# A change to a kernel

A Trainium2 kernel in Tile. Each change is traced through the code before it is run; then its result is given, and at the end why.

## The inputs

The reference program's inputs, by name, type and shape:

~~~text
x: float32 [3125, 256]
src: int32 [50000]
dst: int32 [50000]
edge_attr_64: float32 [50000, 64]
edge_weight: float32 [50000]
L0_gnn_W: float32 [256, 256]
L0_gnn_att_src: float32 [8, 32]
L0_gnn_att_dst: float32 [8, 32]
L0_gnn_bias: float32 [256]
L0_gnn_ln_w: float32 [256]
L0_gnn_ln_b: float32 [256]
L0_ffn_router_w: float32 [8, 256]
L0_ffn_w1: float32 [8, 256, 256]
L0_ffn_b1: float32 [8, 256]
L0_ffn_w2: float32 [8, 256, 256]
L0_ffn_b2: float32 [8, 256]
L1_gnn_W1: float32 [256, 576]
L1_gnn_b1: float32 [256]
L1_gnn_W2: float32 [256, 256]
L1_gnn_b2: float32 [256]
L1_gnn_W_ih: float32 [768, 256]
L1_gnn_b_ih: float32 [768]
L1_gnn_W_hh: float32 [768, 256]
L1_gnn_b_hh: float32 [768]
L1_ffn_router_w: float32 [32, 256]
L1_ffn_router_b: float32 [32]
L1_ffn_W1: float32 [32, 256, 64]
L1_ffn_b1: float32 [32, 64]
L1_ffn_W2: float32 [32, 64, 256]
L1_ffn_b2: float32 [32, 256]
L2_gnn_weight: float32 [256, 256]
L2_gnn_bias: float32 [256]
L2_ffn_Wr: float32 [256, 8]
L2_ffn_br: float32 [8]
L2_ffn_W1: float32 [8, 256, 256]
L2_ffn_b1: float32 [8, 256]
L2_ffn_g1: float32 [8, 256]
L2_ffn_be1: float32 [8, 256]
L2_ffn_m1: float32 [8, 256]
L2_ffn_v1: float32 [8, 256]
L2_ffn_W2: float32 [8, 256, 256]
L2_ffn_b2: float32 [8, 256]
L2_ffn_g2: float32 [8, 256]
L2_ffn_be2: float32 [8, 256]
L2_ffn_m2: float32 [8, 256]
L2_ffn_v2: float32 [8, 256]
L2_ffn_Wo: float32 [8, 256, 256]
L2_ffn_bo: float32 [8, 256]
L3_gnn_c1_w1: float32 [256, 256]
L3_gnn_c1_b1: float32 [256]
L3_gnn_c1_w2: float32 [256, 256]
L3_gnn_c1_b2: float32 [256]
L3_gnn_c1_g: float32 [256]
L3_gnn_c1_b: float32 [256]
L3_gnn_bn1_g: float32 [256]
L3_gnn_bn1_b: float32 [256]
L3_gnn_c2_w1: float32 [256, 256]
L3_gnn_c2_b1: float32 [256]
L3_gnn_c2_w2: float32 [256, 256]
L3_gnn_c2_b2: float32 [256]
L3_gnn_c2_g: float32 [256]
L3_gnn_c2_b: float32 [256]
L3_gnn_bn2_g: float32 [256]
L3_gnn_bn2_b: float32 [256]
L3_ffn_gate_w: float32 [256, 16]
L3_ffn_gate_b: float32 [16]
L3_ffn_w1: float32 [16, 256, 512]
L3_ffn_b1: float32 [16, 512]
L3_ffn_w2: float32 [16, 512, 256]
L3_ffn_b2: float32 [16, 256]
L3_ffn_gamma: float32 [256]
L3_ffn_beta: float32 [256]
~~~

## The kernel

This version passes the check below. Parts that the changes do not touch are left out, as marked.

~~~python
from contextlib import ExitStack, contextmanager, nullcontext
import concourse.bass as bass
import concourse.tile as tile
from concourse import bass_isa, mybir
from concourse._compat import with_exitstack
from concourse.masks import make_identity
F32 = mybir.dt.float32
BF16 = mybir.dt.bfloat16
I32 = mybir.dt.int32
U32 = mybir.dt.uint32
AF = mybir.ActivationFunctionType
OP = mybir.AluOpType
AX = mybir.AxisListType
PSUM = bass.MemoryType.PSUM
P = 128
N = 3125
D = 256
E = 50000
NT = 25
NR = NT * P
LAST = N - (NT - 1) * P
G = 8
NG = 49
NE = NG * G * P
ET = NG * G
K = 2
TR = NR + P
W = D + 8
HEADS = 8
BLOCKS = [(s, min(512, NR - s)) for s in range(0, NR, 512)]
# ... lines 31 to 33 left out
GF = 14
def tiles(k, n, T):
    return (k * N - n) // T + n
SLOTS = max(T * tiles(k, n, T) for k, n, T in ((2, 8, 256), (1, 32, 128), (2, 16, 256)))
# ... lines 38 to 40 left out
W_FIRST = [max(0, int(_edge(t, -1) // P)) for t in range(NT)]
W_LAST = [min(ET - 1, int(-(-_edge(t + 1, 1) // P)) - 1) for t in range(NT)]
W_LAST[NT - 1] = ET - 1
WIN = [[t for t in range(NT) if W_FIRST[t] <= i <= W_LAST[t]] for i in range(ET)]
BT = 18
# ... lines 46 to 51 left out
B_FULL = [int(_count(t, -1) // P) for t in range(NT)]
RUNS = []
for _i in range(ET):
    if RUNS and WIN[_i] == RUNS[-1][2]:
        RUNS[-1][1] = _i + 1
    else:
        RUNS.append([_i, _i + 1, WIN[_i]])
# ... lines 59 to 61 left out
def gnn_ffn_kernel(ctx: ExitStack, tc: tile.TileContext, I: dict, out: bass.AP):
    nc = tc.nc
    V, S, PE = nc.vector, nc.scalar, nc.tensor
# ... lines 65 to 74 stand in the diff
    iota32 = const.tile([P, 32], F32, name="iota32")
    nc.gpsimd.iota(iota32, pattern=[[1, 32]], base=0, channel_multiplier=0,
                   allow_small_or_imprecise_dtypes=True)
    ones1 = const.tile([1, P], F32, name="ones1")
    V.memset(ones1, 1.0)
    zero = const.tile([P, W], F32, name="zero")
    V.memset(zero, 0.0)
    x = const.tile([P, NT, D], F32, name="x")
# ... lines 83 to 96 stand in the diff
    nc.gpsimd.iota(iota256, pattern=[[1, 2 * P]], base=0, channel_multiplier=0,
                   allow_small_or_imprecise_dtypes=True)
    node_id = const.tile([P, NT], F32, name="node_id")
    nc.gpsimd.iota(node_id, pattern=[[P, NT]], base=0, channel_multiplier=1,
                   allow_small_or_imprecise_dtypes=True)
    iota1 = const.tile([P, P], F32, name="iota1")
    nc.gpsimd.iota(iota1, pattern=[[1, P]], base=1, channel_multiplier=0, allow_small_or_imprecise_dtypes=True)
    valid = const.tile([P, NT], F32, name="valid")
    V.tensor_scalar(valid, node_id, N - 0.5, None, op0=OP.is_lt)
    upper = const.tile([P, P], F32, name="upper")
    V.memset(upper, 1.0)
    nc.gpsimd.affine_select(out=upper, in_=upper, compare_op=OP.is_gt, fill=0.0, base=0,
# ... lines 109 to 116 stand in the diff
    sloc = const.tile([P, ET], F32, name="sloc")
# ... lines 118 to 123 stand in the diff
        V.tensor_tensor(dloc, colf["dst"], dloc, op=OP.subtract)
        V.tensor_tensor(wid, dloc, wid, op=OP.is_lt)
        V.scalar_tensor_tensor(wid, dloc, 0.0, wid, op0=OP.is_ge, op1=OP.mult)
        ok = p.tile([P, 1], F32, name="win_ok")
        V.tensor_reduce(ok, wid, AX.X, OP.min)
        col1 = p.tile([P, 1], F32, name="win_1")
        V.memset(col1, 1.0)
        pt = ps.tile([1, 1], F32, name="win_p")
        PE.matmul(pt, ok, col1, start=True, stop=True)
        okf = p.tile([1, 1], F32, name="win_f")
        V.tensor_scalar(okf, pt, P - 0.5, None, op0=OP.is_gt)
        V.tensor_scalar(stile, colf["src"], 1.0 / P, -(P - 1.0) / (2.0 * P), op0=OP.mult, op1=OP.add)
        V.tensor_scalar(stile, stile, 1.5 * 2.0 ** 23, 1.5 * 2.0 ** 23, op0=OP.add, op1=OP.subtract)
        nc.gpsimd.iota(wid, pattern=[[P, ET]], base=0, channel_multiplier=1, allow_small_or_imprecise_dtypes=True)
        V.tensor_scalar(wid, wid, E - 0.5, float(NT), op0=OP.is_ge, op1=OP.mult)
        V.tensor_tensor(stile, stile, wid, op=OP.max)
        V.scalar_tensor_tensor(sloc, stile, -float(P), colf["src"], op0=OP.mult, op1=OP.add)
        V.tensor_scalar(sloc, sloc, 1.0, None, op0=OP.add)
        rt = p.tile([P, NT + 1], F32, name="win_rt")
# ... lines 143 to 146 left out
        po, pc = (ps.tile([P, NT + 1], F32, name="win_p" + k) for k in "oc")
        PE.matmul(pc, ones, rt, start=True, stop=True)
        PE.matmul(po, upper, rt, start=True, stop=True)
        V.scalar_tensor_tensor(sadj, iota256[:, :NT + 1], float(BT * P), po, op0=OP.mult, op1=OP.add)
        V.tensor_scalar(sadj, sadj, -1.0, None, op0=OP.add)
        lo, hi = p.tile([1, NT], F32, name="win_lo"), p.tile([1, NT], F32, name="win_hi")
        for a, b in ((0, NT - 1), (NT - 1, NT)):
            V.tensor_scalar(hi[:, a:b], pc[0:1, a:b], B_TILES[a] * P + 0.5, None, op0=OP.is_lt)
            V.tensor_scalar(lo[:, a:b], pc[0:1, a:b], B_FULL[a] * P - 0.5, None, op0=OP.is_gt)
        V.tensor_tensor(lo, lo, hi, op=OP.mult)
        V.tensor_reduce(hi[:, 0:1], lo, AX.X, OP.min)
# ... lines 158 to 166 stand in the diff
            row = (b * BT + B_FULL[b]) * P
            nc.sync.dma_start(slot_r[row:row + n * P].rearrange("(k p) w -> p k w", p=P),
                              zero[:, :D + 1].unsqueeze(1).to_broadcast([P, n, D + 1]))
    def tables(name, width):
        tabs = [tc.dram_tile([TR, width], F32, name=f"{name}{i}") for i in range(K)]
        for t in tabs:
            nc.sync.dma_start(t.rearrange("(p a) w -> p a w", p=P),
                              zero[:, :width].unsqueeze(1).to_broadcast([P, TR // P, width]))
# ... lines 175 to 183 left out
        V.tensor_tensor(r, r, v, op=OP.mult)
        V.tensor_tensor(r, r, s, op=OP.add)
        V.tensor_scalar(o, r, 0.5, None, op0=OP.mult)
    def rsqrt(pool, o, v, eps, tag):
        t = pool.tile(list(v.shape), F32, name=tag + "_e")
        V.tensor_scalar(t, v, eps, None, op0=OP.add)
        root(pool, t, t, tag)
        V.reciprocal(o, t)
    def norm_tiles(p, src, dst, t0, n):
        st = p.tile([P, n, 6], F32, name="ln_st")
        mv = p.tile([P, n, 2], F32, name="ln_mv")
        rs = p.tile([P, n], F32, name="ln_rs")
        for t in range(n):
            V.bn_stats(st[:, t], src[:, t0 + t])
            V.bn_aggr(mv[:, t], st[:, t])
        rsqrt(p, rs, mv[:, :, 1], EPS, "ln")
        for t in range(n):
            V.tensor_scalar(dst[:, t0 + t], src[:, t0 + t], mv[:, t, 0:1], rs[:, t:t + 1],
                            op0=OP.subtract, op1=OP.mult)
    def layernorm(src, dst):
        with tc.tile_pool(name="ln", bufs=1) as p:
            norm_tiles(p, src, dst, 0, NT)
    def transpose_nodes(src, dst):
        with tc.tile_pool(name="tps", bufs=3, space=PSUM) as ps:
            for s, n in BLOCKS:
                for c in range(2):
                    pt = ps.tile([P, 512], F32, name="tp")
# ... lines 211 to 215 left out
    def transposed(src):
        nonlocal xnT
        with tc.tile_pool(name="xt", bufs=1) as p:
            xnT = p.tile([P, 2, NR], F32, name="xnT")
            transpose_nodes(src, xnT)
            yield
    def load_w(pool, name, rows=2, cols=D):
        t = pool.tile([P, rows, cols], F32, name="w_" + name)
        nc.scalar.dma_start(t, I[name].rearrange("(k p) c -> p k c", p=P))
        return t
    def load_t(pool, name):
        t = pool.tile(list(I[name].shape), F32, name="a_" + name)
# ... lines 228 to 230 left out
        t = pool.tile([P, n], F32, name="b_" + name)
        nc.scalar.dma_start(t, bc_rows(I[name], n))
        return t
# ... lines 234 to 239 stand in the diff
            for g in range(NG):
                gs = slice(g * G, (g + 1) * G)
                row = p.tile([P, G, P], I32, name="e_row")
                kr = I[key + "_row"]
                nc.sync.dma_start(row.rearrange("p t j -> p (t j)"),
# ... lines 245 to 284 left out
    def window_sums(width, messages, scaled, consume):
        with tc.tile_pool(name="wedge", bufs=2) as p, \
                tc.tile_pool(name="wedge_eq", bufs=6) as pe, \
                tc.tile_pool(name="wedge_acc", bufs=3, space=PSUM) as pacc, \
                tc.tile_pool(name="wedge_ps", bufs=3, space=PSUM) as ps:
# ... lines 290 to 309 left out
    def split3(pool, o, v):
        shape = list(v.shape)
        r = pool.tile(shape, F32, name="sp_r")
        V.tensor_copy(o[:, :, 0], v)
        V.tensor_tensor(r, v, o[:, :, 0], op=OP.subtract)
        V.tensor_copy(o[:, :, 1], r)
        V.tensor_tensor(r, r, o[:, :, 1], op=OP.subtract)
        V.tensor_copy(o[:, :, 2], r)
    def dst_hot(pool, g, bufs=None):
        row = pool.tile([P, GF * P], I32, name="w_row", bufs=1)
        kr = I["dst_row"]
        nc.sync.dma_start(row, bass.AP(tensor=kr.tensor, offset=kr.offset + g * GF * P,
                                       ap=[[0, P], [1, GF * P]]))
        hot = {}
# ... lines 324 to 326 left out
            hot[t] = pool.tile([P, GF * P], BF16, name=f"w_hot{k}", **({"bufs": bufs} if bufs else {}))
# ... lines 328 to 330 left out
    def from_dst(o, hot, i, parts, width, start=True):
# ... lines 332 to 336 left out
    def logits(pool, wname, n, bname=None):
# ... lines 338 to 340 left out
        per = min(NT, 512 // n)
        with tc.tile_pool(name="lg_ps", bufs=2, space=PSUM) as ps:
            for t0 in range(0, NT, per):
# ... lines 344 to 349 left out
                pv = pt[:, :m * n].rearrange("p (t e) -> p t e", e=n)
# ... lines 351 to 363 left out
        hot = []
# ... lines 365 to 371 left out
        hot, mx = best(pool, lg, n, 2)
# ... lines 373 to 376 left out
        V.tensor_scalar(w0, r, 1.0, None, op0=OP.add)
        V.reciprocal(w0, w0)
        V.tensor_tensor(r, r, w0, op=OP.mult)
        c, d = (pool.tile([P, NT, n], F32, name="t2" + k) for k in "cd")
        V.tensor_tensor(c, hot[0], w0.unsqueeze(2).to_broadcast([P, NT, n]), op=OP.mult)
        V.tensor_tensor(d, hot[1], r.unsqueeze(2).to_broadcast([P, NT, n]), op=OP.mult)
        V.tensor_tensor(c, c, d, op=OP.add)
        return hot, (w0, r), c
    def transpose_small(pool, src, n, name):
        dst = pool.tile([n, NR], F32, name=name)
        with tc.tile_pool(name="ts_ps", bufs=2, space=PSUM) as ps:
            for s, m in BLOCKS:
                pt = ps.tile([n, 512], F32, name="ts_p")
                for u in range(m // P):
                    PE.transpose(pt[:, u * P:(u + 1) * P], src[:, s // P + u], ident)
                V.tensor_copy(dst[:, s:s + m], pt[:, :m])
        return dst
    def add_expert_bias(pool, c, n, bname, acc):
        cT = transpose_small(pool, c, n, "cT")
        b = load_t(pool, bname)
        with tc.tile_pool(name="eb_ps", bufs=2, space=PSUM) as ps:
            for t in range(NT):
                pt = ps.tile([P, D], F32, name="eb_p")
                PE.matmul(pt, cT[:, t * P:(t + 1) * P], b, start=True, stop=True)
                V.tensor_tensor(acc[:, t], acc[:, t], pt, op=OP.add)
    def experts(pool, n, layers, last, c, acc):
        with tc.tile_pool(name="ex_w", bufs=2) as wp, tc.tile_pool(name="ex_h", bufs=2) as hp, \
                tc.tile_pool(name="ex_ph", bufs=4, space=PSUM) as pph, \
                tc.tile_pool(name="ex_py", bufs=3, space=PSUM) as ppy:
            for e in range(n):
                ws = []
                for i, (name, f, _) in enumerate(layers):
                    w = wp.tile([P, 2, f], F32, name=f"ex_w{i}")
# ... lines 410 to 412 left out
                wl = wp.tile([P, nf, D], F32, name="ex_wl")
# ... lines 414 to 436 left out
    def slots(pool, hot, n, T):
        m = tiles(len(hot), n, T)
        h = pool.tile([P, n, NT], F32, name="sl_h")
        hv = h.rearrange("p e t -> p t e")
        vb = valid.unsqueeze(2).to_broadcast([P, NT, n])
        if len(hot) == 1:
            V.tensor_tensor(hv, hot[0], vb, op=OP.mult)
        else:
            V.tensor_tensor(hv, hot[0], hot[1], op=OP.add)
            V.tensor_tensor(hv, hv, vb, op=OP.mult)
# ... lines 447 to 459 stand in the diff
        V.tensor_tensor_scan(end, zero[:, 0:1].to_broadcast([P, n]), cnt, 0.0, OP.add, OP.add)
        V.tensor_tensor(adj, adj, cum[:, :, NT - 1], op=OP.subtract)
# ... lines 462 to 474 stand in the diff
            V.tensor_tensor(h.rearrange("p e t -> p t e"), o, cum.rearrange("p e t -> p t e"), op=OP.mult)
            f = pool.tile([P, NT], F32, name=f"sl_f{k}")
            V.tensor_reduce(f, h.rearrange("p e t -> p t e"), AX.X, OP.add)
            V.scalar_tensor_tensor(f, f, node_id[:, 0:1], valid, op0=OP.subtract, op1=OP.mult)
# ... lines 479 to 485 stand in the diff
        groups.append(key)
        def put(idx, rows):
            d = nc.gpsimd.indirect_dma_start(out=table, in_=rows, in_offset=None,
                                             out_offset=bass.IndirectOffsetOnAxis(ap=idx, axis=0)).ins
            if len(names) == count - 1:
                for name in names[:-1]:
                    tc.add_manual_dep(d, name, mybir.DependencyInfo(mybir.DependencyClass.Sync,
                                                                    mybir.DependencyReason.DATA), reason="the last")
            elif names:
                tc.declare_no_dep(d, group=key, reason="rows of their own")
# ... lines 496 to 510 stand in the diff
                    tc.tile_pool(name="se_ph", bufs=4, space=PSUM) as pph, \
                    tc.tile_pool(name="se_py", bufs=2, space=PSUM) as ppy:
                last = None
                def load(i):
                    nonlocal last
                    with tc.issue_after(last.ins) if last else nullcontext():
                        e = nc.values_load(eid[0:1, i:i + 1], engines=[mybir.EngineType.SP],
# ... lines 518 to 524 stand in the diff
                        for u in range(nu):
# ... lines 526 to 535 stand in the diff
                    for j in range(nj):
                        ph = pph.tile([P, T], F32, name="se_ph")
                        for c in range(2):
                            PE.matmul(ph[:fp], w[:, c * f + j * P:c * f + j * P + fp], xT[:, c],
                                      start=c == 0, stop=c == 1)
                        S.activation(h[:fp, j], ph[:fp], act, bias=w[:fp, o1 + j:o1 + j + 1])
                    if i + 1 < m:
                        nxt = load(i + 1)
                    py = ppy.tile([P, nu, D], F32, name="se_py")
                    kp = P if f >= P else f + 1
                    for u in range(nu):
# ... lines 547 to 549 left out
                    y = hp.tile([P, nu, D], F32, name="se_y")
                    if f < P:
                        V.tensor_scalar(y, py, 0.0, None, op0=OP.max)
                    else:
# ... lines 554 to 566 stand in the diff
        exs = p.tile([P, NT, 8], F32, name="exs")
        w = load_w(p, "L0_gnn_W")
        with transposed(xn), tc.tile_pool(name="gat_ps", bufs=3, space=PSUM) as ps, \
                tc.tile_pool(name="gat_t", bufs=2) as tp:
            att = {k: load_bc(tp, "L0_gnn_" + k, D) for k in ("att_src", "att_dst")}
            for t in range(NT):
                pt = ps.tile([P, D], F32, name="gat_p")
                for c in range(2):
                    PE.matmul(pt, xnT[:, c, t * P:(t + 1) * P], w[:, c], start=c == 0, stop=c == 1)
                S.copy(hs[:, t, :D], pt)
            for t0 in range(0, NT, 5):
                ts = slice(t0, t0 + 5)
# ... lines 579 to 598 left out
    def gat():
# ... lines 600 to 602 left out
        with tc.tile_pool(name="gat", bufs=1) as p:
# ... lines 604 to 620 left out
            with tc.tile_pool(name="gat_o", bufs=2) as op_:
# ... lines 622 to 624 left out
                def normalise(t0, n, s):
                    ts = slice(t0, t0 + n)
# ... lines 627 to 643 left out
                for t0 in range(0, NT, 5):
                    ts = slice(t0, t0 + 5)
                    b3 = [P, 5, D]
# ... lines 647 to 649 left out
    def add_two(acc, w):
        def add(t, g):
            for k in range(2):
                V.scalar_tensor_tensor(acc[:, t], g[:, k], w[k][:, t:t + 1], acc[:, t], op0=OP.mult, op1=OP.add)
        return add
    def moe_gelu():
        layernorm(x, xn)
        with tc.tile_pool(name="m0", bufs=1) as p:
            with transposed(xn):
                lg = logits(p, "L0_ffn_router_wT", 8)
            hot, w, c = top2(p, lg, 8)
# ... lines 661 to 667 stand in the diff
        whh = load_w(p, "L1_gnn_W_hhT", 2, 3 * D)
        bih = load_t(p, "L1_gnn_b_ih_col")
        bhh = load_t(p, "L1_gnn_b_hh_col")
        bsum = p.tile([P, 6], F32, name="bsum")
        V.tensor_tensor(bsum, bih, bhh, op=OP.add)
# ... lines 673 to 728 left out
    def block_transposed(pool, ps, src, t0, nt, name):
        o = pool.tile([P, 2, 512], F32, name=name)
        for c in range(2):
            pt = ps.tile([P, 512], F32, name="bt_p")
            for u in range(nt):
                PE.transpose(pt[:, u * P:(u + 1) * P], src[:, t0 + u, c * P:(c + 1) * P], ident)
            S.copy(o[:, c, :nt * P], pt[:, :nt * P])
        return o
    class Router:
        def __init__(self, p, n, count, wname, bname=None, bias=None):
# ... lines 739 to 744 left out
        def block(self, sp, bp, ps, t0, nt, acc=None):
# ... lines 746 to 748 left out
            pt = ps.tile([P, 512], F32, name="bt_p")
# ... lines 750 to 754 left out
            pv = pt[:, :nt * n].rearrange("p (t e) -> p t e", e=n)
# ... lines 756 to 766 left out
            b3 = [P, nt, n]
# ... lines 768 to 782 left out
            pt = ps.tile([P, 512], F32, name="bt_p")
# ... lines 784 to 786 left out
            S.copy(cT[:, :nt * P], pt[:n, :nt * P])
            for t in range(0, nt, 2):
                m = min(2, nt - t)
                pt = ps.tile([P, 512], F32, name="bt_p")
                for v in range(m):
                    PE.matmul(pt[:, v * D:(v + 1) * D], cT[:, (t + v) * P:(t + v + 1) * P], self.bias,
# ... lines 793 to 801 stand in the diff
                zero_slots()
                zero_buckets(slot_r)
                a_parts = p.tile([P, NT, 3, 16], BF16, name="gw_ap")
                with tc.tile_pool(name="gw_s", bufs=1) as tp:
                    split3(tp, a_parts, ad)
                with tc.tile_pool(name="gw_e", bufs=2) as ep, tc.tile_pool(name="gw_eq", bufs=6) as eqp, \
                        tc.tile_pool(name="gw_b", bufs=2) as bp, tc.tile_pool(name="gw_t", bufs=1) as sp, \
                        tc.tile_pool(name="gw_acc", bufs=3, space=PSUM) as pacc, \
                        tc.tile_pool(name="gw_pa", bufs=2, space=PSUM) as ppa, \
                        tc.tile_pool(name="gw_bt", bufs=3, space=PSUM) as pbt:
# ... lines 812 to 814 left out
                    acc = {}
                    def consume(t, s):
                        b3 = [P, HEADS, D // HEADS]
# ... lines 818 to 825 left out
                        if t % 4 == 3 or t == NT - 1:
                            t0 = t - t % 4
                            nt = t + 1 - t0
                            ts = slice(t0, t + 1)
                            norm_tiles(sp, xn, xn, t0, nt)
                            b3 = [P, nt, D]
# ... lines 832 to 836 left out
                    for g in range(ET // GF):
# ... lines 838 to 844 left out
                        pv = pa[:, :GF * 16].rearrange("p (u k) -> p u k", k=16)
# ... lines 846 to 857 left out
                        for u in range(GF):
# ... lines 859 to 862 left out
                            for k, t in enumerate(WIN[i]):
                                if i == W_FIRST[t]:
                                    acc[t] = pacc.tile([P, 512], F32, name="gw_acc")
                                    own = bp.tile([P, W], F32, name="gw_own")
                                    V.tensor_tensor(own[:, :D].rearrange("p (h c) -> p h c", h=HEADS),
# ... lines 868 to 870 left out
                                    V.tensor_copy(own[:, D:], exs[:, t])
                                    PE.matmul(acc[t][:, :W], ident, own, start=True, stop=False)
                                PE.matmul(acc[t][:, :W], eq[:, k * P:(k + 1) * P], m[:, u],
# ... lines 874 to 880 stand in the diff
        p_tab = tc.dram_tile([NR, D], F32, name="mp_p")
        q_tab = tc.dram_tile([NR, D], F32, name="mp_q")
        with transposed(xn), tc.tile_pool(name="mp", bufs=1) as p:
            w1 = {k: load_w(p, "L1_gnn_W1T_" + k) for k in "ab"}
            w1c = load_t(p, "L1_gnn_W1T_c")
            b1 = load_bc(p, "L1_gnn_b1", D)
            with tc.tile_pool(name="mp_ps", bufs=4, space=PSUM) as ps, tc.tile_pool(name="mp_t", bufs=3) as tp:
                for t0 in range(0, NT, 5):
                    o = {k: tp.tile([P, 5, D], F32, name="mp_o" + k) for k in "ab"}
# ... lines 890 to 921 left out
            with tc.tile_pool(name="gru", bufs=2) as q, \
                    tc.tile_pool(name="gru_ps", bufs=3, space=PSUM) as ps, \
# ... lines 924 to 926 left out
    def bucket_slots(p, pos):
        acc = p.tile([P, ET], F32, name="bk_pos")
        for b in range(NT + 1):
            eq, cum = (p.tile([P, ET], F32, name="bk_" + k, bufs=2) for k in ("eq", "cum"))
            V.tensor_scalar(eq, stile, float(b), None, op0=OP.is_equal)
            V.tensor_tensor_scan(cum, zero[:, 0:1].to_broadcast([P, ET]), eq, sadj[:, b:b + 1], OP.add, OP.add)
            V.tensor_tensor(cum if b else acc, cum, eq, op=OP.mult)
            if b:
                V.tensor_tensor(acc, acc, cum, op=OP.add)
# ... lines 936 to 961 stand in the diff
                    r = ep.tile([P, GF, D + 1], F32, name="mq_r", bufs=3)
                    V.tensor_copy(r[:, :, D], sloc[:, g * GF:(g + 1) * GF])
                    for u in range(0, GF, 2):
                        pt = ps.tile([P, 2, D], F32, name="mq_pe")
                        for v in range(2):
                            i = g * GF + u + v
                            PE.matmul(pt[:, v], ea[:, (u + v) * P:(u + v + 1) * P], w1c, start=True, stop=False)
                            from_dst(pt[:, v], hot, i, q_parts, D, start=False)
                        S.copy(r[:, u:u + 2, :D], pt)
# ... lines 971 to 973 left out
        with tc.tile_pool(name="mb", bufs=1) as p, tc.tile_pool(name="mb_e", bufs=2) as ep, \
                tc.tile_pool(name="mb_b", bufs=2) as bp, tc.tile_pool(name="mb_g", bufs=1) as gp, \
                tc.tile_pool(name="mb_acc", bufs=2, space=PSUM) as pacc, \
# ... lines 977 to 983 left out
            for s, n in BLOCKS:
# ... lines 985 to 991 left out
                for u in range(n // P):
# ... lines 993 to 1000 left out
                    acc = pacc.tile([P, 512], F32, name="mb_acc")
                    for k0 in range(0, B_TILES[b], GB):
                        m = min(GB, B_TILES[b] - k0)
                        r = ep.tile([P, GB, D + 1], F32, name="mb_r", bufs=3)
                        row = (b * BT + k0) * P
# ... lines 1006 to 1018 left out
                        for h0 in range(0, m, 2):
# ... lines 1020 to 1025 left out
                            S.activation(f[:, h0:h1, :D], f[:, h0:h1, :D], AF.Relu)
                        for k in range(m):
                            PE.matmul(acc[:, :W], eq[:, k], f[:, k], start=k0 + k == 0, stop=k0 + k == B_TILES[b] - 1)
                    S.copy(seg[:, u], acc[:, :W])
                block(gp, gps, gpt, s, n, seg, hT)
    def moe_top1():
        layernorm(x, xn)
        with tc.tile_pool(name="m1", bufs=1) as p:
# ... lines 1034 to 1041 stand in the diff
        V.tensor_tensor(sq, v, v, op=OP.mult)
        V.tensor_scalar(a, sq, 1 / 13, 1 / 11, op0=OP.mult, op1=OP.add)
        for k in (9, 7, 5, 3, 1):
            V.tensor_tensor(a, a, sq, op=OP.mult)
            V.tensor_scalar(a, a, 1 / k, None, op0=OP.add)
        V.tensor_tensor(a, a, v, op=OP.mult)
        V.tensor_scalar(b, v, -1.0, 1.0, op0=OP.mult, op1=OP.add)
        V.reciprocal(b, b)
        V.scalar_tensor_tensor(b, v, 1.0, b, op0=OP.add, op1=OP.mult)
        S.activation(b, b, AF.Ln)
        V.scalar_tensor_tensor(b, b, 0.5, a, op0=OP.mult, op1=OP.subtract)
        V.tensor_scalar(sq, v, 0.25, None, op0=OP.is_ge)
        V.tensor_tensor(b, b, sq, op=OP.mult)
        V.tensor_tensor(o, a, b, op=OP.add)
# ... lines 1056 to 1059 left out
    def hyper():
# ... lines 1061 to 1067 left out
        with tc.tile_pool(name="hy_x", bufs=1) as px:
# ... lines 1069 to 1112 left out
            with tc.tile_pool(name="hy", bufs=1) as p:
# ... lines 1114 to 1162 left out
                with transposed(u), tc.tile_pool(name="hy_ps", bufs=3, space=PSUM) as ps:
# ... lines 1164 to 1221 left out
        with transposed(xn), tc.tile_pool(name="m2", bufs=1) as p:
# ... lines 1223 to 1630 left out
    def hconvs(windowed, h_tab1=None):
# ... lines 1632 to 1634 left out
        with tc.tile_pool(name="hc", bufs=1) as p:
            hT = p.tile([P, 2, NR], F32, name="hc_hT")
            def conv(c, inT):
# ... lines 1638 to 1642 left out
                if not ready:
# ... lines 1644 to 1646 left out
                    with ExitStack() as st:
# ... lines 1648 to 1650 left out
                        ps = st.enter_context(tc.tile_pool(name="hc_ps", bufs=4, space=PSUM))
# ... lines 1652 to 1674 left out
                with tc.tile_pool(name="hc_a", bufs=2) as q, \
                        tc.tile_pool(name="hc_pt", bufs=1 if windowed else 3, space=PSUM) as pst, \
                        tc.tile_pool(name="hc_pa", bufs=1 if windowed else 3, space=PSUM) as ps:
# ... lines 1678 to 1726 left out
            with tc.tile_pool(name="hc_f", bufs=3, space=PSUM) as ps, tc.tile_pool(name="hc_ft", bufs=2) as tp:
                for t in range(NT):
# ... lines 1729 to 1731 left out
                    r = tp.tile([P, D], F32, name="hc_fr")
                    V.tensor_tensor(r, xn[:, t], pt, op=OP.add)
                    V.scalar_tensor_tensor(x[:, t], r, 0.0, x[:, t], op0=OP.max, op1=OP.add)
    def moe_relu():
        layernorm(x, xn)
        with tc.tile_pool(name="m3", bufs=1) as p:
            gamma = load_bc(p, "L3_ffn_gamma", D)
            beta = load_bc(p, "L3_ffn_beta", D)
# ... lines 1740 to 1766 stand in the diff
        hconvs(True, h_tab)
        moe_relu()
# ... lines 1769 to 1774 stand in the diff
        mpnn()
        moe_top1()
        hyper()
# ... lines 1778 to 1785 stand in the diff
        return np.ascontiguousarray(a)
    i = {k: np.asarray(v) for k, v in inputs.items()}
    o = {"x": c(i["x"])}
    for k in ("src", "dst"):
        v = np.concatenate([i[k], np.full(NE - E, N, i[k].dtype)])
        o[k + "_row"] = v
        o[k + "_col"] = c(v.reshape(ET, P).T)
    v = np.concatenate([i["edge_weight"], np.zeros(NE - E, i["edge_weight"].dtype)])
    o["ew_col"] = c(v.reshape(ET, P).T)
# ... lines 1795 to 1809 left out
    def lanes(w1, b1, w2, b2=None):
        n, _, f = w1.shape
# ... lines 1812 to 1842 left out
~~~

## The check

Each version is built for the chip and then run in the instruction-level simulator with its race detector on. The run must end, and the outputs must be finite and agree with the reference within bounds. A version can fail by a data race, a semaphore race, a deadlock, NaN or inf, wrong values, a read of memory that it has not written, or a refusal by the build. The simulator fills memory that was never written with NaN and refuses most reads of bytes that still belong to an earlier tile. Tile gives a tile its slot at its first write; tiles of one tag take their slots in the order in which the code first writes them, while other ready work may be reordered; a deadlock over slots is found when the kernel is built.

## Change 1, to the kernel above

~~~diff
--- before.py
+++ after.py
@@ -65,10 +65,6 @@
     const = ctx.enter_context(tc.tile_pool(name="const", bufs=1))
     ident = const.tile([P, P], F32, name="ident")
     make_identity(nc, ident)
-    lower = const.tile([P, P], F32, name="lower")
-    V.memset(lower, 1.0)
-    nc.gpsimd.affine_select(out=lower, in_=lower, compare_op=OP.is_gt, fill=0.0, base=0,
-                            pattern=[[-1, P]], channel_multiplier=1)
     spare = const.tile([P, 1], F32, name="spare")
     nc.gpsimd.iota(spare, pattern=[[0, 1]], base=NR, channel_multiplier=1,
                    allow_small_or_imprecise_dtypes=True)
@@ -83,14 +79,13 @@
     V.memset(x[:, NT - 1], 0.0)
     nc.sync.dma_start(x[:, :NT - 1], I["x"][:(NT - 1) * P].rearrange("(t p) d -> p t d", p=P))
     nc.sync.dma_start(x[:LAST, NT - 1], I["x"][(NT - 1) * P:])
-    xn = const.tile([P, NT, D], F32, name="xn")
+    xw = const.tile([P, NT, D + 1], F32, name="xn")
+    xn = xw[:, :, :D]
     xnT = None
     col, colf, lead = {}, {}, {}
     for k in ("src", "dst"):
         col[k] = const.tile([P, ET], I32, name=k + "_col")
         nc.scalar.dma_start(col[k], I[k + "_col"])
-        colf[k] = const.tile([P, ET], F32, name=k + "_colf")
-        V.tensor_copy(colf[k], col[k])
     ew = const.tile([P, ET], F32, name="ew")
     nc.scalar.dma_start(ew, I["ew_col"])
     iota256 = const.tile([P, 2 * P], F32, name="iota256")
@@ -109,8 +104,8 @@
                             pattern=[[1, P]], channel_multiplier=-1)
     ones = const.tile([P, P], F32, name="ones")
     V.memset(ones, 1.0)
-    slot_x = tc.dram_tile([SLOTS + P, D], F32, name="slot_x")
-    slot_y = tc.dram_tile([SLOTS + P, D], F32, name="slot_y")
+    slot_x = tc.dram_tile([SLOTS + P, D + 1], F32, name="slot_x")
+    rows_y = tc.dram_tile([2 * NR + P, D], F32, name="rows_y")
     dloc = const.tile([P, ET], F32, name="dloc")
     flag = const.tile([1, 1], I32, name="flag")
     stile = const.tile([P, ET], F32, name="stile")
@@ -118,6 +113,9 @@
     sadj = const.tile([P, NT + 1], F32, name="sadj")
     with tc.tile_pool(name="win", bufs=1) as p, tc.tile_pool(name="win_ps", bufs=1, space=PSUM) as ps:
         wid = p.tile([P, ET], F32, name="win_w")
+        for k in ("src", "dst"):
+            colf[k] = p.tile([P, ET], F32, name=k + "_colw")
+            V.tensor_copy(colf[k], col[k])
         for a, b, ts in RUNS:
             nc.gpsimd.memset(dloc[:, a:b], float(ts[0] * P))
             nc.gpsimd.memset(wid[:, a:b], float(len(ts) * P))
@@ -158,9 +156,10 @@
         V.tensor_tensor(okf, okf, hi[:, 0:1], op=OP.mult)
         V.tensor_copy(flag, okf)
     def zero_slots():
-        for tab, n in ((slot_x, SLOTS + P), (slot_y, P)):
-            nc.sync.dma_start(tab[:n].rearrange("(a p) w -> p a w", p=P),
-                              zero[:, :D].unsqueeze(1).to_broadcast([P, n // P, D]))
+        nc.sync.dma_start(slot_x.rearrange("(a p) w -> p a w", p=P),
+                          zero[:, :D + 1].unsqueeze(1).to_broadcast([P, SLOTS // P + 1, D + 1]))
+        for k in range(2):
+            nc.sync.dma_start(rows_y[P + k * NR + N:P + (k + 1) * NR], zero[:NR - N, :D])
     def zero_buckets(slot_r):
         for b in range(NT):
             n = B_TILES[b] - B_FULL[b]
@@ -234,6 +233,7 @@
     def gather(dst, table, idx):
         nc.gpsimd.indirect_dma_start(out=dst, out_offset=None, in_=table,
                                      in_offset=bass.IndirectOffsetOnAxis(ap=idx, axis=0))
+    lower = None
     def edge_sums(key, tabs, width, messages, scaled, first):
         with tc.tile_pool(name="edge", bufs=2) as p, \
                 tc.tile_pool(name="edge_ps", bufs=6, space=PSUM) as ps:
@@ -447,13 +447,14 @@
         cum = pool.tile([P, n, NT], F32, name="sl_c")
         V.tensor_tensor_scan(cum.rearrange("p e t -> p (e t)"), zero[:, 0:1].to_broadcast([P, n * NT]),
                              h.rearrange("p e t -> p (e t)"), 0.0, OP.add, OP.add)
-        rt, adj, cnt = (pool.tile([P, n], F32, name="sl_" + k) for k in ("rt", "adj", "cnt"))
+        rt, adj, cnt, total = (pool.tile([P, n], F32, name="sl_" + k) for k in ("rt", "adj", "cnt", "tot"))
         V.tensor_reduce(rt, h, AX.X, OP.add)
         with tc.tile_pool(name="sl_ps", bufs=1, space=PSUM) as ps:
             po, pc = ps.tile([P, n], F32, name="sl_po"), ps.tile([P, n], F32, name="sl_pc")
             PE.matmul(pc, ones, rt, start=True, stop=True)
             PE.matmul(po, upper, rt, start=True, stop=True)
-            V.tensor_scalar(cnt, pc, 1.0 / T, (T - 1) / (2.0 * T), op0=OP.mult, op1=OP.add)
+            V.tensor_copy(total, pc)
+            V.tensor_scalar(cnt, total, 1.0 / T, (T - 1) / (2.0 * T), op0=OP.mult, op1=OP.add)
             V.tensor_scalar(cnt, cnt, 2.0 ** 23, 2.0 ** 23, op0=OP.add, op1=OP.subtract)
             V.tensor_tensor(adj, po, rt, op=OP.add)
         end = pool.tile([P, n], F32, name="sl_e")
@@ -462,13 +463,13 @@
         V.tensor_tensor(cnt, end, cnt, op=OP.subtract)
         V.scalar_tensor_tensor(adj, cnt, float(T), adj, op0=OP.mult, op1=OP.add)
         V.tensor_scalar(adj, adj, P - 1.0, None, op0=OP.add)
-        le = pool.tile([1, m, n], F32, name="sl_le")
-        V.tensor_tensor(le, end[0:1].unsqueeze(1).to_broadcast([1, m, n]),
-                        iota256[0:1, :m].unsqueeze(2).to_broadcast([1, m, n]), op=OP.is_le)
-        ef = pool.tile([1, m], F32, name="sl_ef")
+        le = pool.tile([P, m, n], F32, name="sl_le")
+        V.tensor_tensor(le, cnt.unsqueeze(1).to_broadcast([P, m, n]),
+                        iota256[:, :m].unsqueeze(2).to_broadcast([P, m, n]), op=OP.is_le)
+        ef = pool.tile([P, m], F32, name="sl_ef")
         V.tensor_reduce(ef, le, AX.X, OP.add)
         eid = pool.tile([1, m], I32, name="sl_eid")
-        V.tensor_scalar(eid, ef, n - 1.0, None, op0=OP.min)
+        V.tensor_scalar(eid, ef[0:1], -1.0, None, op0=OP.add)
         V.tensor_tensor(cum, cum, adj.unsqueeze(2).to_broadcast([P, n, NT]), op=OP.add)
         pos = []
         for k, o in enumerate(hot):
@@ -479,7 +480,17 @@
             i = pool.tile([P, NT], I32, name=f"sl_i{k}")
             V.tensor_scalar(i, f, node_id[:, 0:1], None, op0=OP.add)
             pos.append(i)
-        return pos, eid
+        V.scalar_tensor_tensor(adj, cnt, float(T), total, op0=OP.mult, op1=OP.add)
+        V.tensor_copy(end[:, 0:1], adj[:, 0:1])
+        V.tensor_tensor(end[:, 1:], adj[:, 1:], adj[:, :n - 1], op=OP.subtract)
+        V.tensor_tensor(le, le, end.unsqueeze(1).to_broadcast([P, m, n]), op=OP.mult)
+        V.tensor_reduce(ef, le, AX.X, OP.add)
+        V.scalar_tensor_tensor(ef, iota256[:, :m], -float(T), ef, op0=OP.mult, op1=OP.add)
+        lim = pool.tile([P, m, T // P], F32, name="sl_lim")
+        for u in range(T // P):
+            V.tensor_scalar(lim[:, :, u], ef, -float(u * P), node_id[:, 0:1], op0=OP.add, op1=OP.is_gt)
+            V.tensor_scalar(lim[:, :, u], lim[:, :, u], 2.0 ** 20, node_id[:, 0:1], op0=OP.mult, op1=OP.add)
+        return pos, eid, lim
     groups = []
     def scatter(table, count):
         names, key = [], f"scatter{len(groups)}"
@@ -496,15 +507,19 @@
             tc.add_to_no_dep_group(key, d)
             names.append(d.name)
         return put
-    def sparse_experts(hot, n, T, name, f, act, add, beside=iter(())):
+    def sparse_experts(hot, n, T, name, f, act, beside=iter(())):
         m, nu, nj, fp = tiles(len(hot), n, T), T // P, -(-f // P), min(f, P)
         o1, o2 = 2 * f, 2 * f + nj
         with tc.tile_pool(name="se", bufs=1) as p:
-            pos, eid = slots(p, hot, n, T)
+            V.tensor_scalar(xw[:, :, D], node_id, float(P), None, op0=OP.add)
+            pos, eid, lim = slots(p, hot, n, T)
             put = scatter(slot_x[:P + m * T], len(hot) * NT)
             for k in range(len(hot)):
                 for t in range(NT):
-                    put(pos[k][:, t:t + 1], xn[:, t])
+                    if k:
+                        V.tensor_scalar(xw[:, t, D:], xw[:, t, D:], float(NR), None, op0=OP.add)
+                    put(pos[k][:, t:t + 1], xw[:, t])
+            back = scatter(rows_y, m * nu)
             with tc.tile_pool(name="se_w", bufs=4) as wp, tc.tile_pool(name="se_x", bufs=3) as xp, \
                     tc.tile_pool(name="se_h", bufs=3) as hp, \
                     tc.tile_pool(name="se_pt", bufs=2, space=PSUM) as ppt, \
@@ -518,7 +533,7 @@
                                            min_val=0, max_val=n - 1)
                     w = wp.tile([P, o2 + nj * D], F32, name="se_w")
                     last = nc.sync.dma_start(w, I[name][bass.ds(e * P, P)])
-                    r = xp.tile([P, nu, D], F32, name="se_r")
+                    r = xp.tile([P, nu, D + 1], F32, name="se_r")
                     nc.sync.dma_start(r, slot_x[P + i * T:P + (i + 1) * T].rearrange("(u p) d -> p u d", p=P))
                     pt = ppt.tile([P, 2, T], F32, name="se_pt")
                     for c in range(2):
@@ -526,10 +541,12 @@
                             PE.transpose(pt[:, c, u * P:(u + 1) * P], r[:, u, c * P:(c + 1) * P], ident)
                     xT = xp.tile([P, 2, T], F32, name="se_xT")
                     V.tensor_copy(xT, pt)
-                    return w, xT
+                    to = xp.tile([P, nu], I32, name="se_to")
+                    V.tensor_tensor(to, r[:, :, D], lim[:, i], op=OP.min)
+                    return w, xT, to
                 nxt = load(0)
                 for i in range(m):
-                    w, xT = nxt
+                    w, xT, to = nxt
                     h = hp.tile([P, nj, T], F32, name="se_h")
                     if f < P:
                         V.memset(h[f:f + 1], 1.0)
@@ -554,13 +571,21 @@
                         out_y = V.tensor_copy(y, py)
                         with tc.issue_after(out_y.ins):
                             next(beside, None)
-                    nc.gpsimd.dma_start(slot_y[P + i * T:P + (i + 1) * T].rearrange("(u p) d -> p u d", p=P), y)
-            with tc.tile_pool(name="se_g", bufs=6) as gp:
-                for t in range(NT):
-                    g = gp.tile([P, len(hot), D], F32, name="se_g")
-                    for k in range(len(hot)):
-                        gather(g[:, k], slot_y[:P + m * T], pos[k][:, t:t + 1])
-                    add(t, g)
+                    for u in range(nu):
+                        back(to[:, u:u + 1], y[:, u])
+        def collect(pool, t0, nt):
+            g = pool.tile([P, len(hot), 4, D], F32, name="se_g")[:, :, :nt]
+            for k in range(len(hot)):
+                row = P + k * NR + t0 * P
+                nc.sync.dma_start(g[:, k], rows_y[row:row + nt * P].rearrange("(t p) d -> p t d", p=P))
+            return g
+        return collect
+    def gathered(collect, add):
+        with tc.tile_pool(name="se_g", bufs=3) as gp:
+            for s, n in BLOCKS:
+                g = collect(gp, s // P, n // P)
+                for u in range(n // P):
+                    add(s // P + u, g[:, :, u])
     def attention(p, h_tab):
         hs = p.tile([P, NT, W], F32, name="hs")
         ad = p.tile([P, NT, 16], F32, name="ad")
@@ -661,7 +686,7 @@
             for t0 in range(0, NT, 5):
                 V.tensor_tensor(x[:, t0:t0 + 5], x[:, t0:t0 + 5], xn[:, t0:t0 + 5], op=OP.add)
             add_expert_bias(p, c, 8, "L0_ffn_b2", x)
-            sparse_experts(hot, 8, 256, "L0_ffn_lanes", 256, AF.Gelu, add_two(x, w))
+            gathered(sparse_experts(hot, 8, 256, "L0_ffn_lanes", 256, AF.Gelu), add_two(x, w))
     def gru(p):
         w2 = load_w(p, "L1_gnn_W2T")
         wih = load_w(p, "L1_gnn_W_ihT", 2, 3 * D)
@@ -793,9 +818,9 @@
                               start=True, stop=True)
                 V.tensor_tensor(acc[:, t0 + t:t0 + t + m], acc[:, t0 + t:t0 + t + m],
                                 pt[:, :m * D].rearrange("p (t d) -> p t d", d=D), op=OP.add)
-    def gat_gelu(slot_r, beside):
+    def gat_gelu(mp, slot_r, beside):
         h_tab = tc.dram_tile([NR, W], F32, name="gat_h")
-        with tc.tile_pool(name="m0", bufs=1) as mp:
+        if True:
             router = Router(mp, 8, 2, "L0_ffn_router_wT", bias="L0_ffn_b2")
             with tc.tile_pool(name="gw", bufs=1) as p:
                 hs, ad, exs = attention(p, h_tab)
@@ -874,7 +899,7 @@
                                           start=False, stop=i == W_LAST[t])
                                 if i == W_LAST[t]:
                                     consume(t, acc.pop(t)[:, :W])
-            sparse_experts(router.hot, 8, 256, "L0_ffn_lanes", 256, AF.Gelu, add_two(x, router.w), beside)
+            return sparse_experts(router.hot, 8, 256, "L0_ffn_lanes", 256, AF.Gelu, beside), router.w
     def mpnn():
         layernorm(x, xn)
         tabs = tables("mp", W)
@@ -936,26 +961,41 @@
             if b == NT:
                 V.tensor_copy(pos, acc)
             yield
-    def mpnn_buckets(pos, slot_r):
-        layernorm(x, xn)
-        with tc.tile_pool(name="mq", bufs=1) as p:
+    def mpnn_buckets(pos, slot_r, collect, weights):
+        with tc.tile_pool(name="mq", bufs=1) as p, tc.tile_pool(name="mq_t", bufs=1) as tp, \
+                tc.tile_pool(name="mq_ps", bufs=2, space=PSUM) as pbt:
             q_parts = p.tile([P, NT, 3, D], BF16, name="mq_q")
             w1c = load_t(p, "L1_gnn_W1T_c")
-            with transposed(xn), tc.tile_pool(name="mq_w", bufs=1) as wp, \
-                    tc.tile_pool(name="mq_ps", bufs=4, space=PSUM) as ps, tc.tile_pool(name="mq_t", bufs=2) as tp:
-                w1b = load_w(wp, "L1_gnn_W1T_b")
-                for t0 in range(0, NT, 5):
-                    o = tp.tile([P, 5, D], F32, name="mq_o")
-                    for t in range(5):
-                        pt = ps.tile([P, D], F32, name="mq_pt")
+            w1b = load_w(p, "L1_gnn_W1T_b")
+            add = add_two(x, weights)
+            def prepare(s, n):
+                t0, nt = s // P, n // P
+                g = collect(tp, t0, nt)
+                for u in range(nt):
+                    add(t0 + u, g[:, :, u])
+                norm_tiles(tp, x, xn, t0, nt)
+                xT = block_transposed(tp, pbt, xn, t0, nt, "mq_xT")
+                for t in range(0, nt, 2):
+                    m = min(2, nt - t)
+                    pt = pbt.tile([P, 512], F32, name="bt_p")
+                    for v in range(m):
                         for c in range(2):
-                            PE.matmul(pt, xnT[:, c, (t0 + t) * P:(t0 + t + 1) * P], w1b[:, c],
+                            PE.matmul(pt[:, v * D:(v + 1) * D], xT[:, c, (t + v) * P:(t + v + 1) * P], w1b[:, c],
                                       start=c == 0, stop=c == 1)
-                        S.copy(o[:, t], pt)
-                    split3(tp, q_parts[:, t0:t0 + 5], o)
+                    pv = pt[:, :m * D].rearrange("p (t d) -> p t d", d=D)
+                    o = q_parts[:, t0 + t:t0 + t + m]
+                    r = tp.tile([P, 2, D], F32, name="mq_r3")[:, :m]
+                    S.copy(o[:, :, 0], pv)
+                    V.tensor_tensor(r, pv, o[:, :, 0], op=OP.subtract)
+                    S.copy(o[:, :, 1], r)
+                    V.tensor_tensor(o[:, :, 2], r, o[:, :, 1], op=OP.subtract)
+            blocks = list(BLOCKS)
             put = scatter(slot_r, ET)
             with tc.tile_pool(name="mq_e", bufs=2) as ep, tc.tile_pool(name="mq_p", bufs=4, space=PSUM) as ps:
                 for g in range(ET // GF):
+                    ahead = WIN[min((g + 2) * GF, ET) - 1][-1]
+                    while blocks and blocks[0][0] <= ahead * P:
+                        prepare(*blocks.pop(0))
                     ea = ep.tile([64, GF * P], F32, name="mq_ea")
                     nc.sync.dma_start(ea, I["edge_attrT"][:, g * GF * P:(g + 1) * GF * P])
                     hot = dst_hot(ep, g)
@@ -1034,8 +1074,8 @@
             with transposed(xn):
                 lg = logits(p, "L1_ffn_router_wT", 32, "L1_ffn_router_b")
             hot, _ = best(p, lg, 32, 1)
-            sparse_experts(hot, 32, 128, "L1_ffn_lanes", 64, AF.Relu,
-                           lambda t, g: V.tensor_tensor(x[:, t], x[:, t], g[:, 0], op=OP.add))
+            gathered(sparse_experts(hot, 32, 128, "L1_ffn_lanes", 64, AF.Relu),
+                     lambda t, g: V.tensor_tensor(x[:, t], x[:, t], g[:, 0], op=OP.add))
     def artanh(pool, o, v, tag):
         shape = list(v.shape)
         sq, a, b = (pool.tile(shape, F32, name=f"{tag}_{k}") for k in ("sq", "a", "b"))
@@ -1740,27 +1780,43 @@
             with transposed(xn):
                 lg = logits(p, "L3_ffn_gate_w", 16, "L3_ffn_gate_b")
             hot, w, c = top2(p, lg, 16)
-            def add(t, g):
-                if t == 0:
-                    add_expert_bias(p, c, 16, "L3_ffn_b2", xn)
-                add_two(xn, w)(t, g)
-            sparse_experts(hot, 16, 256, "L3_ffn_lanes", 512, AF.Relu, add)
-            layernorm(xn, xn)
-            for t0 in range(0, NT, 5):
-                ts = slice(t0, t0 + 5)
-                b3 = [P, 5, D]
-                V.tensor_tensor(xn[:, ts], xn[:, ts], gamma.unsqueeze(1).to_broadcast(b3), op=OP.mult)
-                V.tensor_tensor(x[:, ts], x[:, ts], beta.unsqueeze(1).to_broadcast(b3), op=OP.add)
-                V.tensor_tensor(x[:, ts], x[:, ts], xn[:, ts], op=OP.add)
+            def later():
+                add_expert_bias(p, c, 16, "L3_ffn_b2", xn)
+                yield
+                for t0 in range(0, NT, 5):
+                    ts = slice(t0, t0 + 5)
+                    V.tensor_tensor(x[:, ts], x[:, ts], beta.unsqueeze(1).to_broadcast([P, 5, D]), op=OP.add)
+                    yield
+            side = later()
+            collect = sparse_experts(hot, 16, 256, "L3_ffn_lanes", 512, AF.Relu, side)
+            for _ in side:
+                pass
+            add = add_two(xn, w)
+            with tc.tile_pool(name="se_g", bufs=3) as gp, tc.tile_pool(name="m3_s", bufs=2) as sp:
+                for s0, n in BLOCKS:
+                    t0, nt = s0 // P, n // P
+                    ts = slice(t0, t0 + nt)
+                    g = collect(gp, t0, nt)
+                    for u in range(nt):
+                        add(t0 + u, g[:, :, u])
+                    norm_tiles(sp, xn, xn, t0, nt)
+                    V.tensor_tensor(xn[:, ts], xn[:, ts], gamma.unsqueeze(1).to_broadcast([P, nt, D]), op=OP.mult)
+                    V.tensor_tensor(x[:, ts], x[:, ts], xn[:, ts], op=OP.add)
+                    for a, b in ((t0, min(t0 + nt, NT - 1)),):
+                        if a < b:
+                            nc.sync.dma_start(out[a * P:b * P].rearrange("(t p) d -> p t d", p=P), x[:, a:b])
+                    if t0 + nt == NT:
+                        nc.sync.dma_start(out[(NT - 1) * P:], x[:LAST, NT - 1])
     layernorm(x, xn)
     in_windows = nc.values_load(flag[0:1, 0:1], min_val=0, max_val=1)
     with tc.If(in_windows == 1) as branch:
         slot_r = tc.dram_tile([B_ROWS + 2 * P, D + 1], F32, name="slot_r")
         with tc.tile_pool(name="bk", bufs=1) as p:
             pos = p.tile([P, ET], I32, name="bk_i")
-            with tc.tile_pool(name="bk_t", bufs=1) as tp:
-                gat_gelu(slot_r, bucket_slots(tp, pos))
-            mpnn_buckets(pos, slot_r)
+            with tc.tile_pool(name="m0", bufs=1) as mp:
+                with tc.tile_pool(name="bk_t", bufs=1) as tp:
+                    collect, weights = gat_gelu(mp, slot_r, bucket_slots(tp, pos))
+                mpnn_buckets(pos, slot_r, collect, weights)
         moe_top1()
         h_tab = tc.dram_tile([NR, D], F32, name="hc_tabc1")
         hyper_bn(h_tab)
@@ -1769,6 +1825,12 @@
     with branch.Else(), tc.tile_pool(name="lead", bufs=1) as p:
         for k in ("src", "dst"):
             lead[k] = p.tile([P, ET], I32, name=k + "_lead")
+            colf[k] = p.tile([P, ET], F32, name=k + "_colf")
+            V.tensor_copy(colf[k], col[k])
+        lower = p.tile([P, P], F32, name="lower")
+        V.memset(lower, 1.0)
+        nc.gpsimd.affine_select(out=lower, in_=lower, compare_op=OP.is_gt, fill=0.0, base=0,
+                                pattern=[[-1, P]], channel_multiplier=1)
         zero_slots()
         gat()
         moe_gelu()
@@ -1778,8 +1840,6 @@
         moe_bn()
         hconvs(False)
         moe_relu()
-    nc.sync.dma_start(out[:(NT - 1) * P].rearrange("(t p) d -> p t d", p=P), x[:, :NT - 1])
-    nc.sync.dma_start(out[(NT - 1) * P:], x[:LAST, NT - 1])
 def layout(inputs):
     import numpy as np
     def c(a):
~~~

### Trace

1. The diff in order, no judgement.
- `lower` leaves `const`, becomes `None` before `edge_sums`, and is built in the Else branch's `lead` pool.
- `xn` becomes the view `xw[:, :, :D]` of a [P, 25, 257] tile.
- `colf` moves to pool `win`, and again to `lead` in the Else branch.
- `slot_x` gains a column; `slot_y` gives way to `rows_y` [6528, 256]; `zero_slots` changes.
- `slots`: new tiles `total`, `lim`; `le` and `ef` go to 128 partitions; `eid` formula changes; returns three values.
- `sparse_experts`: column D carries the destination row, `to` tile in `se_x`, `back` scatters, `add` dropped, `collect` returned; `gathered` added.
- `moe_gelu`, `moe_top1`, `gat_gelu` call the new form; pool `m0` moves to the caller.
- `mpnn_buckets`: blocks prepared ahead, pools `mq_t`, `mq_ps` (2 PSUM), alongside `mq_p` (4 PSUM).
- `moe_relu`: generator `later()` passed as `beside`; it calls `add_expert_bias`; output DMAs move into this function.

2. Sizes. `tiles(2,8,256)` = 6242//256+8 = 32, `tiles(1,32,128)` = 3093//128+32 = 56, `tiles(2,16,256)` = 6234//256+16 = 40. SLOTS = max(8192, 7168, 10240) = 10240. `slot_x` has 81 groups of 128 rows; the zero source supplies `SLOTS // P + 1` = 81 groups, and `zero` is 264 wide, so 257 columns exist. The pads of `rows_y` are rows 128+k*3200+3125 to 128+(k+1)*3200, 75 rows, matching `zero[:75, :D]`. These bytes are written before `collect` reads them.

3. Are `eid` and `lim` right? `cnt` becomes the first tile of each expert. `le` is start <= i, and its sum minus 1 picks the last expert that starts at or before i. Start of expert 0 is 0, so `eid` >= 0. An empty middle expert shares its start with the next one, and the later is chosen. Tiles past the end choose n-1. `adj` = start*T+total; its differences summed under `le` telescope to `adj[eid]`; minus i*T this is the number of filled slots left. For T = 256, count 300, start 0: i=0 gives 300, so u=0 and u=1 are full; i=1 gives 44, so partitions 0 to 43 of u=0. Past the end the value is <= 0. `adj` is overwritten only after `cum` has used it. Correct.

4. Destination rows. `xw[:, :, D]` = node+128, then +3200 for k=1 before that scatter, a write after a read that the framework orders. For a filled slot `min(row, 2**20+p)` is the row. An empty slot gives p, or 0 where column D is still zero. So several `back` DMAs, and several partitions of one DMA, may write rows 0 to 127. In the slot scatter the overlap of spare rows was between (k=0,t=24) and (k=1,t=24), and the latter is the last put, which waits on all others. In `back`, empty tiles in the middle meet without a wait, under `declare_no_dep`. The Trainium skill says of an indirect scatter that repeated destination indices in one DMA leave one writer's data, and that DMAs on one queue are not ordered. Rows below 128 are never read by `collect`, whose rows start at P, so values are safe. Whether the detector objects to unordered writes in a declared group is not shown; this remains a possible race.

5. Does the scatter close? `scatter(rows_y, m * nu)` is matched by m trips of nu calls: 64, 56 and 80. The last put takes edges to all others, so `collect` comes after every row.

6. `mpnn_buckets`. For g=0 `ahead` is `WIN[27][-1]`; blocks with start <= ahead*128 are prepared, so every tile up to `ahead` lies in a prepared block. At the last g, `ahead` = 24 and block start 3072 <= 3072 is taken. PSUM: `bt_p` [P,512] is one bank, times 2; `mq_pe` is one bank, times 4; 6 of 8. In `pt` the v=0 group ends before v=1 starts, so clearing the bank's bits harms nothing. The first two parts of `q_parts` come from ScalarE copies, the third from a subtract written as BF16; no reduction is involved. Closed.

7. `colf` and `lower`. The If branch is traced while `colf` names the `win` tiles, whose pool has closed; printed window code uses `dloc`, `stile`, `sloc`. Omitted lines in that branch could read `colf`; nothing printed does. The Else branch rebinds both names before `gat()`.

8. `moe_relu`: what runs inside the expert loop? `collect = sparse_experts(hot, 16, 256, "L3_ffn_lanes", 512, AF.Relu, side)`. With f = 512, `if f < P` is false, so trip i=0 reaches `out_y = V.tensor_copy(y, py)` and `next(beside, None)`. The first `next` executes `add_expert_bias(p, c, 16, "L3_ffn_b2", xn)`.

9. Which PSUM pools are open then? The `with` that holds the loop opens `se_pt` bufs=2, `se_ph` bufs=4, `se_py` bufs=2.
- `pt` [P, 2, 256] F32: 2048 bytes, one bank, x2 = 2.
- `ph` [P, 256] F32: 1024 bytes, padded to one bank, x4 = 4.
- `py` [P, 2, 256] F32: 2048 bytes, one bank, x2 = 2.
The total is 8 banks. The Trainium skill's PSUM page gives 8 banks of 2 KiB per partition, so none is free.

10. Does `add_expert_bias` need PSUM? It calls `transpose_small`, which opens `tc.tile_pool(name="ts_ps", bufs=2, space=PSUM)` and takes `ts_p` [16, 512] F32, 2048 bytes per partition, one bank each: 2 more. After that closes, `eb_ps` bufs=2 with [P, 256] takes 2 again. At this point 8+2 = 10 banks are asked for. Could the se pools have closed? No: the call is inside trip 0, and the remaining trips go on using `pph` and `ppy`. Could this have worked before? Before, `add` ran at t==0 in the `se_g` loop, after the PSUM `with` had ended, so all 8 banks were free. The other user of `beside`, `bucket_slots`, takes only SBUF tiles and VectorE work, so it never met the limit.

11. Is the path traced at all? `moe_relu()` is called in both branches of the `If`, and both are built. The sum does not depend on data or schedule.

12. Remaining: the output DMAs cover rows of tiles 0 to 23 by block (the last block has a=b=24 and is skipped) and then `out[(NT - 1) * P:]` with 53 rows. All rows are covered once. `beta` is added to `x` in five groups, beside the expert loop, before the `x` update. These are right.

13. Weighing. The spare-row writes of step 4 are a possible race at run time. The PSUM demand of steps 8 to 10, ten banks where eight exist, is certain and is met while the kernel is built, before any simulation. It could alternatively show as a slot wait that never clears, but pools nested over a full PSUM point to a refusal for space. The forecast is that the build refuses the kernel at `ts_ps` in the first expert trip of `moe_relu`.

Verdict before the run: the build refuses it (chance of passing: 5 in 100).

### Result

The version was refused by the build.

~~~text
ValueError: Not enough space for pool "ts_ps" with 4 kb per partition, max_allocated=0 in MemoryType.PSUM. There was 0 banks left
  Pool allocated at kernel.py:387
  line 1900, in kernel: gnn_ffn_kernel(tc, aps, out)
~~~

## Trying a fix

Steps 8 to 10 found it: the message's `ts_ps`, 4 kb for two banks, meets 0 banks left under `se_pt`, `se_ph` and `se_py`. The bias needs free PSUM and an `xn` already scattered, so it belongs after the call; smaller `se_ph` would touch every layer that calls `sparse_experts`.

~~~diff
--- before.py
+++ after.py
@@ -1782,6 +1782,4 @@
             hot, w, c = top2(p, lg, 16)
             def later():
-                add_expert_bias(p, c, 16, "L3_ffn_b2", xn)
-                yield
                 for t0 in range(0, NT, 5):
                     ts = slice(t0, t0 + 5)
@@ -1792,4 +1790,5 @@
             for _ in side:
                 pass
+            add_expert_bias(p, c, 16, "L3_ffn_b2", xn)
             add = add_two(xn, w)
             with tc.tile_pool(name="se_g", bufs=3) as gp, tc.tile_pool(name="m3_s", bufs=2) as sp:
~~~

After `sparse_experts` returns, its eight PSUM banks are free, so `ts_ps` and then `eb_ps` take two each. The bias still reaches `xn` after the slot scatters have read it and before `add`. The `beta` additions stay beside the expert loop. The patch adds no tile. What the build error may have hidden weighs more: SBUF space in `mpnn_buckets`, and the unordered spare-row writes of step 4. Chance of passing: 66 in 100.

The patched version failed with a data race.

~~~text
RaceCondition: Single-core race (core 0)
WRITE(rows_y_98) without proper synchronization with prior op WRITE(rows_y_98) that updates DMASW0_49 to 7184, but this WRITE only waited on DMASW0_49 >= 7168. Both are SDMA packets (numbered per (queue, engine) ring, over the whole run, in the order their producers registered them): prior is packets on SWDGE queue 0 (qPoolDynamic) engines 0,1,2,3,4,5,6,7,8,9,10,11,12,13,14,15 (#448 on engine 0); current is packets on SWDGE queue 0 (qPoolDynamic) engines 0,1,2,3,4,5,6,7,8,9,10,11,12,13,14,15 (#449 on engine 0): the two DMAs spray these bytes over their engines differently (or the simulator doe [cut]
[cut]
~~~

### A second try, on top of the first

The first fault is gone: the build passes, and the run shows the race that step 4 left open. The message, cut at its end, names two `rows_y` writes on queue 0; the later waits for 7168, not the 7184 of the earlier. Real destinations differ, so the shared rows are those of empty slots: `min` sends them to row p or 0. With T = 256 a tile with at most 127 filled slots leaves empty ones in both u = 0 and u = 1, and both `back` DMAs write the same rows under `declare_no_dep`. The group needs a row of its own for every empty slot. Rows `P + 2 * NR + i * T + u * P + p` supply it, `SLOTS` at most. They exceed every real row, so `max` also overrides zero and stale entries. Waits between the DMAs would undo the group.

~~~diff
--- before.py
+++ after.py
@@ -106,5 +106,5 @@
     V.memset(ones, 1.0)
     slot_x = tc.dram_tile([SLOTS + P, D + 1], F32, name="slot_x")
-    rows_y = tc.dram_tile([2 * NR + P, D], F32, name="rows_y")
+    rows_y = tc.dram_tile([2 * NR + P + SLOTS, D], F32, name="rows_y")
     dloc = const.tile([P, ET], F32, name="dloc")
     flag = const.tile([1, 1], I32, name="flag")
@@ -488,7 +488,9 @@
         V.scalar_tensor_tensor(ef, iota256[:, :m], -float(T), ef, op0=OP.mult, op1=OP.add)
         lim = pool.tile([P, m, T // P], F32, name="sl_lim")
+        own = pool.tile([P, m], F32, name="sl_own")
+        V.tensor_scalar(own, iota256[:, :m], float(T), node_id[:, 0:1], op0=OP.mult, op1=OP.add)
         for u in range(T // P):
-            V.tensor_scalar(lim[:, :, u], ef, -float(u * P), node_id[:, 0:1], op0=OP.add, op1=OP.is_gt)
-            V.tensor_scalar(lim[:, :, u], lim[:, :, u], 2.0 ** 20, node_id[:, 0:1], op0=OP.mult, op1=OP.add)
+            V.tensor_scalar(lim[:, :, u], ef, -float(u * P), node_id[:, 0:1], op0=OP.add, op1=OP.is_le)
+            V.scalar_tensor_tensor(lim[:, :, u], own, float(P + 2 * NR + u * P), lim[:, :, u], op0=OP.add, op1=OP.mult)
         return pos, eid, lim
     groups = []
@@ -543,5 +545,5 @@
                     V.tensor_copy(xT, pt)
                     to = xp.tile([P, nu], I32, name="se_to")
-                    V.tensor_tensor(to, r[:, :, D], lim[:, i], op=OP.min)
+                    V.tensor_tensor(to, r[:, :, D], lim[:, i], op=OP.max)
                     return w, xT, to
                 nxt = load(0)
~~~

A filled slot has `lim` 0 and keeps its row; an empty one gets a row that no other slot of the layer names. The largest index is 128 + 6400 + 10240 - 1 = 16767, the last row of `rows_y`, and every value is exact in F32. The new tile costs at most 224 bytes per partition. Left as risks are SBUF space and a later race, in `collect` or the reuse of `rows_y` by the next layer. Chance of passing: 82 in 100.

The patched version passed the check.

The run confirms that both faults are cured for the check, though the patched version was not run on a chip. The bank shortage is cured, and distinct rows for empty slots replace the shared ones without added waits. `add_expert_bias` no longer runs beside the expert loop; only the `beta` additions do. Rows 0 to 127 of `rows_y` are now unused. The hunks of the second try were not tested one by one.

## Why change 1 failed

First fault: a PSUM pool opened inside trip 0 adds its banks to those of every pool still open around the call, and the Trainium skill's PSUM page gives 8 banks per partition. Before the change, the L3 `add` called the helper at `t == 0` of the gather loop, after the expert pools had closed.

Second fault: `declare_no_dep` removes the order between the scatters of a group, so the group passes the check only if no two of its DMAs that nothing else orders write one row, read or unread. The queue itself does not order DMAs across engines, nor, within one ring, a later write after an earlier one. Before the change, each tile of `y` went by a plain DMA to its own rows of `slot_y`, so empty slots had places of their own. In `slot_x`, the spare rows were shared only with the last put, which waits on all the others.

On a chip. The build refuses this version, so no program exists and nothing reaches a chip.

The trace in hindsight. The forecast of a build refusal was right; steps 8 to 10 decided it. The result settles the hedge in step 13: the builder refuses the pool for want of space.

Step 4 left open whether the detector objects to unordered writes in a declared group. The first try's run shows that it does, even though `collect` reads none of those rows. The race was certain as well, but the build error hid it. Step 4's finding that the values are safe holds, since nothing reads those rows, but the check refuses the unordered writes all the same. The patched version passed once every empty slot had its own row.

Step 7 rested on left-out lines for other readers of `colf`; the patched version passed with those lines as they are.

To carry over. When work is moved into a callback or generator that runs inside a loop, add the PSUM pools its helpers open to those already open around the call, in banks and for each caller's shapes. When writes are declared free of order, give any two that no other wait orders separate destinations, padding and unread rows included.
